# A change to a kernel

A Trainium2 kernel in raw Bass. Each change is traced through the code before it is run; then its result is given, and at the end why.

## The inputs

From the reference program:

~~~python
kernel_name = 'mk_macaron_d1_jaxref_r8_df00b2'
~~~

The reference program's inputs, by name, type and shape:

~~~text
L0_attn_x: float32 [4, 512, 128]
L0_attn_Wq: float32 [128, 128]
L0_attn_Wk: float32 [128, 128]
L0_attn_Wv: float32 [128, 128]
L0_ffn_ln1_g: float32 [128]
L0_ffn_ln1_b: float32 [128]
L0_ffn_ln2_g: float32 [128]
L0_ffn_ln2_b: float32 [128]
L0_ffn_wq: float32 [128, 128]
L0_ffn_bq: float32 [128]
L0_ffn_wk: float32 [128, 128]
L0_ffn_bk: float32 [128]
L0_ffn_wv: float32 [128, 128]
L0_ffn_bv: float32 [128]
L0_ffn_wo: float32 [128, 128]
L0_ffn_bo: float32 [128]
L0_ffn_gate_w: float32 [128, 8]
L0_ffn_gate_b: float32 [8]
L0_ffn_w1: float32 [8, 128, 512]
L0_ffn_b1: float32 [8, 512]
L0_ffn_w2: float32 [8, 512, 128]
L0_ffn_b2: float32 [8, 128]
~~~

## The kernel

This version passes the check below. Parts that the changes do not touch are left out, as marked.

~~~python
from contextlib import ExitStack
import numpy as np
import concourse.bass as bass
from concourse import mybir
F32 = mybir.dt.float32
BF16 = mybir.dt.bfloat16
I32 = mybir.dt.int32
U32 = mybir.dt.uint32
ALU = mybir.AluOpType
ACT = mybir.ActivationFunctionType
AX = mybir.AxisListType
P = 128
B, T = 4, 512
TT = T // P
NT = B * TT
NH, HD = 16, 8
E, F = 8, 512
FC = F // P
# ... lines 19 to 22 left out
Q_PART = (0, 0, 0, 1, 1, 2)
K_PART = (0, 1, 2, 0, 1, 0)
RUNS = ((0, 3), (3, 2), (5, 1))
STACK = len(Q_PART) * HD
# ... lines 27 to 45 stand in the diff
              (("x", 0), ("u", 0), ("x", 1), ("u", 1), ("x", 2), ("x", 3), ("u", 2), ("u", 3)))
NEXT = {(2, 2): 0, (3, 0): 1, (3, 2): 2, (3, 3): 3, (4, 2): 4}
PREPARED = len(NEXT)
def stat_number(layer, rows, b):
    n = layer * 4 * B + 1
# ... lines 51 to 56 stand in the diff
    def add(self, ins, by=1):
        ins.then_inc(self.sem, by)
        self.n += by
        return ins
# ... lines 61 to 64 left out
    def leave(self, rounds):
        assert self.n - self.start == self.per, (self.n - self.start, self.per)
        self.n = self.start + rounds * self.per
# ... lines 68 to 109 left out
def program(nc, x, params, experts, out):
    with ExitStack() as ctx:
        def sb(name, shape, dt=F32):
            return ctx.enter_context(nc.sbuf_tensor(name, shape, dt))
        def sem(name):
            return ctx.enter_context(nc.semaphore(name))
# ... lines 116 to 122 stand in the diff
        N = sb("N", [P, NT, P])
        Nb = sb("Nb", [P, 2, TT, P])
        Y = sb("Y", [P, NT, P])
        stats = sb("stats", [P, NT, 6])
        mv = sb("mv", [P, NT, 2])
# ... lines 128 to 131 left out
        rest = sb("rest", [P, 2, 2, T])
# ... lines 133 to 148 left out
        yt = sb("yt", [P, DEEP, P])
        xt = sb("xt", [P, DEEP, P])
        xT = [sb(f"xT{i}", [P, P]) for i in range(2)]
        mid = [sb(f"mid{i}", [P, FC, P]) for i in range(2)]
# ... lines 153 to 164 left out
        nt = sb("nt", [P, E])
        nti = sb("nti", [P, E], I32)
        lowers = sb("lowers", [P, E, E])
        first = sb("first", [P, E])
        slotf = sb("slotf", [P, NT])
# ... lines 170 to 184 stand in the diff
        AT_pT, AT_q, AT_k = ([flat[:, i * T:(i + 1) * T] for i in (a, a + 1)] for a in (8, 10, 12))
        AT_v = [N[:, b * TT:(b + 1) * TT, :].rearrange("p t d -> p (t d)") for b in range(B)]
        hT2 = Pb[:, 6:8, :, :].rearrange("p a b t -> p (a b) t")
# ... lines 188 to 190 left out
        PS = ctx.enter_context(nc.psum_tensor("PS", [P, 8, T], F32))
        def pr(name, rows=P):
            a, b = _AT[name]
            return par[0:rows, a:b]
        S = {n: sem(n) for n in (
            "x_loaded0", "x_loaded1", "x_loaded2", "x_loaded3", "loaded", "x_stored",
            "q_clear", "v_ones", "ones_ready", "k_ones", "setup_done", "dve_step", "pool_step",
            "stat_done", "rstd_ready", "rows_ready", "hT_filled", "hT_ready", "qkv_filled", "v_read",
# ... lines 199 to 204 left out
            "w_loaded0", "w_loaded1", "w_loaded2", "w_loaded3", "w_loaded4", "w_loaded5", "xt_loaded0", "xt_loaded1", "xt_loaded2", "xt_loaded3", "xt_loaded4", "xt_loaded5", "xt_full", "xT_ready", "mid_full", "mid_ready", "y_full", "y_ready",
            "y_stored0", "y_stored1", "y_stored2", "y_stored3", "y_stored4", "y_stored5", "yt_free",
# ... lines 207 to 209 left out
        def link(eng, tally, ins):
            tally.add(ins)
            eng.wait_ge(tally.sem, tally.now())
# ... lines 213 to 216 left out
        def _(sp):
            def load_x(b):
                sp.dma_start(X[:, b * TT:(b + 1) * TT, :],
                             x[b * T:(b + 1) * T, :].rearrange("(t p) d -> p t d", p=P)).then_inc(S[f"x_loaded{b}"], 16)
            load_x(0)
            sp.dma_start(par[:, :], params).then_inc(S["loaded"], 16)
            for b in range(1, B):
                load_x(b)
            sp.wait_ge(S["ones_ready"], 1)
            for i in range(2):
                sp.dma_start(Ks[i][SROWS:SROWS + PARTS, :, :],
                             onesb[0:PARTS, :].unsqueeze(1).to_broadcast([PARTS, NH // 2, T])).then_inc(S["k_ones"], 16)
            def load_stacks(i, b):
                for r in range(2):
                    for src, to in ((q_dram, Qs[i][r * STACK:(r + 1) * STACK, r::2, :]), (k_dram, Ks[i][r * STACK:(r + 1) * STACK, :, :])):
                        v = src[bass.ds(b, 1), :, :, :].rearrange("o (s r) m t -> m s (o r) t", r=2)[:, :, r, :]
                        sp.dma_start(to, v).then_inc(S[f"qk_loaded{i}"], 16)
                sp.dma_start(Vs[i][:, :, :, :].rearrange("p c h w -> p (c h w)"),
                             Vall[:, bass.ds(b, 1), :].rearrange("p o w -> p (o w)")).then_inc(S[f"v_loaded{i}"], 16)
            def load_max(n, buf, i, h0):
                sp.wait_ge(S["maxT_ready"], n)
                for p in range(PARTS):
                    sp.dma_start(Qs[i][SROWS + p:SROWS + p + 1, h0:h0 + GROUP, :],
                                 MT[p * GROUP:(p + 1) * GROUP, buf, :]).then_inc(S["max_loaded"], 16)
            def load_weights(j, i, through=None):
                e = sp.value_load(owni[0:1, bass.ds(j, 1)], min_val=0, max_val=E - 1)
                if through is not None:
                    sp.wait_ge(S["y_ready"], through)
                sp.dma_start(W[i], experts[bass.ds(e, 1), :, :].rearrange("o p w -> p (o w)")).then_inc(S[f"w_loaded{i}"], 16)
            for layer in range(2):
                for b in range(B):
                    n = layer * B + b
                    for part in range(PARTS):
                        for j, dst in ((0, q_dram), (1, k_dram)):
                            if part < 2:
                                sp.wait_ge(S[("firsts_ready", "mids_ready")[part]], 2 * n + 1 + j)
                            else:
                                sp.wait_ge(S[("q_parts", "k_parts")[j]], n + 1)
                            g, count = RUNS[part if j == 0 else PARTS - 1 - part]
                            to = dst[b, :, :, :].rearrange("h (d g) t -> (h d) g t", d=HD)[:, g:g + count, :]
                            src = parts[:, b % 2, j, Q_PART[g]:Q_PART[g] + 1, :].to_broadcast([P, count, T]) if j == 0 else \
                                parts[:, b % 2, j, 0:count, :]
                            sp.dma_start(to, src).then_inc(S[f"parts_stored{b % 2}"], 16)
                    if b == 0:
                        sp.wait_ge(S["parts_stored0"], STORED * (2 * layer + 1))
                        sp.wait_ge(S["v_read"], layer * B + 1)
                        if layer == 0:
                            sp.wait_ge(S["q_clear"], 1)
                        else:
                            sp.wait_ge(S["ring_full"], layer * (PRO + 2 * PER))
                        load_stacks(0, 0)
                for i in range(2):
                    sp.wait_ge(S[f"parts_stored{i}"], STORED * 2 * (layer + 1))
                sp.wait_ge(S["v_read"], B * (layer + 1))
                mt = layer * (1 + 2 * 2 * GROUPS)
                load_max(mt + 1, 0, 0, 0)
                if layer == 0:
                    sp.wait_ge(S["q_clear"], 2)
                with sp.Fori(0, 2) as it:
                    for k in range(2 * GROUPS):
                        if k == 0:
                            sp.wait_ge(S["pv_done"], it * (4 * GROUPS) + (2 + layer * 8 * GROUPS))
                            load_stacks(1, it * 2 + 1)
                        if k == GROUPS:
                            sp.wait_ge(S["pv_done"], it * (4 * GROUPS) + (2 + 2 * GROUPS + layer * 8 * GROUPS))
# ... lines 282 to 284 left out
                sp.wait_ge(S["max_loaded"], 16 * PARTS * (1 + 4 * GROUPS) * (layer + 1))
                for b in range(B):
                    sp.wait_ge(S["n_ready"], layer * B + b + 1)
                    sp.dma_start(n_dram[b * T:(b + 1) * T, :].rearrange("(t p) d -> p t d", p=P),
                                 N[:, b * TT:(b + 1) * TT, :]).then_inc(S["n_stored"], 16)
# ... lines 290 to 301 stand in the diff
            for b in range(B):
                sp.wait_ge(S["ffn_done"], B + b + 1)
                sp.dma_start(out[b * T:(b + 1) * T, :].rearrange("(t p) d -> p t d", p=P),
                             X[:, b * TT:(b + 1) * TT, :]).then_inc(S["x_stored"], 16)
            sp.wait_ge(S["x_stored"], 16 * B)
        @block.gpsimd
        def _(pool):
# ... lines 309 to 312 left out
            def inverse_deviations(layer, rows, b, shifted=False):
                t = slice(b * TT, (b + 1) * TT)
                n = stat_number(layer, rows, b)
                pool.wait_ge(S["stat_done"], n)
                if shifted:
                    step.add(nc.gpsimd.tensor_scalar(shift[:, t], mv[:, t, 0], -1.0, None, ALU.mult))
                link(pool, step, nc.gpsimd.tensor_scalar(rstd[:, t, 0], mv[:, t, 1], EPS, 1.0, ALU.add, ALU.mult))
                power = nc.gpsimd.tensor_tensor(rstd[:, t, 0], rstd[:, t, 0], nhalf[:, t], ALU.pow)
                if shifted:
                    link(pool, step, power)
                    power = nc.gpsimd.tensor_tensor(shift[:, t], shift[:, t], rstd[:, t, 0], ALU.mult)
                power.then_inc(S["rstd_ready"], 1)
            def last_part(layer, b):
                n = layer * B + b
                pool.wait_ge(S["mids_ready"], 2 * n + 2)
                nc.gpsimd.tensor_tensor(parts[:, b % 2, 1, 2, :], rest[:, b % 2, 1, :], parts[:, b % 2, 1, 1, :],
                                        ALU.subtract).then_inc(S["k_parts"], 1)
            def split_max(buf, ring_read):
                m, part = M[:, buf, :, :], Mp[:, buf, :, :, :]
                pool.wait_ge(S["ring_read"], ring_read)
                link(pool, step, nc.gpsimd.tensor_tensor(part[:, :, 0, :], m, zero[:, :, :], ALU.add))
                link(pool, step, nc.gpsimd.tensor_tensor(Mr[:, :, :], m, part[:, :, 0, :], ALU.subtract))
# ... lines 335 to 341 stand in the diff
                    inverse_deviations(layer, rows, b, shifted=(rows == "u"))
                for b in range(B - 1):
                    last_part(layer, b)
# ... lines 345 to 349 left out
                with pool.Fori(0, 2) as it:
                    step.enter(it, 2 * GROUPS * 3)
                    for k in range(2 * GROUPS):
                        n_read = DVE_READ[("max",) + lookahead(k - 1, 7, 1)] if k else 0
                        split_max((k + 1) % 2, it * DPER + (read0 + DPRO + n_read))
                step.leave(2)
# ... lines 356 to 374 stand in the diff
                                                 yt[:, j % DEEP, :], None).then_inc(S[f"y_stored{j % DEEP}"], 16)
                    if j >= BEHIND:
                        freed(layer, j - BEHIND)
                for j in range(TILES - BEHIND, TILES):
# ... lines 379 to 383 left out
        def _(pe):
            ident = pr("ident")
            mm = nc.tensor.matmul
            pe.wait_ge(S["loaded"], 16)
            pe.wait_ge(S["setup_done"], 1)
            def stage_prep(layer):
                for b in range(B):
                    n = layer * B + b
                    pe.wait_ge(S["rows_ready"], n + 1)
                    for c in range(TT):
                        last = nc.tensor.transpose(PS[:, 2, c * P:(c + 1) * P], Nb[:, b % 2, c, :], ident)
# ... lines 395 to 398 left out
                    for j, w in enumerate(("wq", "wk")):
                        mm(PS[:, 3 + j, :], pr(w), hT[:, b % 2, :], start=True, stop=True).then_inc(S["qkv_filled"], 1)
                    if b:
                        pe.wait_ge(S["v_read"], n)
                    for c in range(TT):
                        last = mm(PS[:, 5, c * P:(c + 1) * P], hT[:, b % 2, c * P:(c + 1) * P], pr("wv"), start=True, stop=True)
                    last.then_inc(S["qkv_filled"], 1)
                    if layer == 0 and b == 0:
                        pe.wait_ge(S["gates_ready"], 1)
                        mm(PS[:, 7, 0:E], pr("ones"), gateW[:, :], start=True, stop=True)
                        mm(PS[:, 7, E:2 * E], xT[0][:, :], pr("gate_w"), start=True, stop=True).then_inc(S["gates_full"], 1)
# ... lines 410 to 413 left out
            def max_scores(slot_, i, h, c):
                return mm(PS[:, slot_, :], Qs[i][0:SROWS, h, c * P:(c + 1) * P], Ks[i][0:SROWS, h // 2, :],
# ... lines 416 to 440 left out
            def stage_heads(layer):
# ... lines 442 to 448 left out
                with pe.Fori(0, 2) as it:
# ... lines 450 to 462 left out
                    def values(k, kc):
# ... lines 464 to 466 left out
                        for j in range(GROUP):
                            h = (k % GROUPS) * GROUP + j
                            last = mm(PS[32 * j:32 * j + VW, 6, :], Vs[i][:, kc, h, :],
# ... lines 470 to 472 left out
                    def head_rows(k):
                        s = fill(("oT", k))
                        pe.wait_ge(S["o_read"], it * (2 * GROUPS) + (layer * 4 * GROUPS + k + 1))
                        for c in range(TT):
                            last = nc.tensor.transpose(PS[:, s, c * P:(c + 1) * P], oS[:, k % 2, c * P:(c + 1) * P], ident)
                        last.then_inc(S["ring_full"], 1)
                    def outputs_T(i):
                        s = fill(("OT", i))
                        pe.wait_ge(S["ring_read"], it * DPER + (read0 + DPRO + DVE_READ["oT", GROUPS * (i + 1) - 1]))
                        for c in range(TT):
                            last = nc.tensor.transpose(PS[:, s, c * P:(c + 1) * P], O[:, c, :], ident)
                        last.then_inc(S["ring_full"], 1)
                    def project(i):
                        s = fill(("wo", i))
                        pe.wait_ge(S["ring_read"], it * DPER + (read0 + DPRO + DVE_READ["OT", i]))
                        for c in range(TT):
                            last = mm(PS[:, s, c * P:(c + 1) * P], OT[:, c * P:(c + 1) * P], pr("wo"), start=True, stop=True)
                        last.then_inc(S["ring_full"], 1)
                    for k in range(2 * GROUPS):
# ... lines 492 to 495 left out
                        for u in range(8):
# ... lines 497 to 499 left out
                            for y in range(2):
                                kc = 2 * half + y
                                last = mm(PS[:, 2 + 2 * (u % 2) + y, :], Ks[i][0:SROWS + PARTS, h // 2, kc * P:(kc + 1) * P],
# ... lines 503 to 538 left out
            def logits(layer, b):
                pe.wait_ge(S["hT2_ready"], layer * B + b + 1)
                for c in range(TT):
                    t = b * TT + c
                    last = mm(PS[:, 4, t * E:(t + 1) * E], hT2[:, b, c * P:(c + 1) * P], gateW[:, :], start=True, stop=True)
                last.then_inc(S["logits_full"], 1)
            def stage_routing(layer):
                pe.wait_ge(S["u_ready"], layer + 1)
                for b in range(B):
                    for c in range(TT):
                        last = nc.tensor.transpose(PS[:, b, c * P:(c + 1) * P], U[:, b * TT + c, :], ident)
# ... lines 550 to 555 left out
                mm(full, allb[:, :], hot[:, NT:NT + 1, :].to_broadcast([P, NT + 1, E]), start=True, stop=False)
                for t in range(NT):
                    mm(PS[:, 7, (t + 1) * E:(NT + 1) * E], allb[:, :], hot[:, t:t + 1, :].to_broadcast([P, NT - t, E]),
                       start=False, stop=False)
                mm(full, beforeb[:, :], hot[:, :, :].rearrange("p t e -> p (t e)"), start=False, stop=True).then_inc(S["ranks_full"], 1)
                for b in range(B):
                    pe.wait_ge(S["places_ready"], layer * B + b + 1)
# ... lines 563 to 600 stand in the diff
                    if c == 0:
                        pe.wait_ge(S["a_rows"], b + 1)
                        if b:
                            pe.wait_ge(S["a_qk_read"], 2 * b)
                        for t in range(TT):
                            last = nc.tensor.transpose(PS[:, 0, t * P:(t + 1) * P], Nb[:, b % 2, t, :], ident)
                        last.then_inc(S["a_hT_filled"], 1)
                    elif c == 1:
# ... lines 609 to 611 left out
                        mm(PS[:, 1, :], pr("aq"), hb, start=True, stop=True).then_inc(S["a_qkv_full"], 1)
                    elif c == 2:
                        mm(PS[:, 0, :], pr("ak"), hb, start=True, stop=True).then_inc(S["a_qkv_full"], 1)
                    else:
                        pe.wait_ge(S["a_qk_read"], 2 * b + 1)
                        for t in range(TT):
                            last = mm(PS[:, 1, t * P:(t + 1) * P], hb[:, t * P:(t + 1) * P], pr("av"), start=True, stop=True)
                        last.then_inc(S["a_qkv_full"], 1)
                def scores(b, c):
# ... lines 621 to 625 left out
                    mm(PS[:, 3 + c % 2, 0:w], AT_q[b % 2][:, c * P:w], AT_k[b % 2][:, 0:w],
# ... lines 627 to 632 left out
                def turn(b, c):
                    pe.wait_ge(S["a_exp"], b * TT + c + 1)
                    if b * TT + c >= 2:
                        turned_read((b * TT + c - 2) // TT, (c - 2) % TT)
                    for kc in range(c + 1):
                        last = nc.tensor.transpose(PS[:, 5 + c % 2, kc * P:(kc + 1) * P], AT_p[b % 2][:, c, kc * P:(kc + 1) * P], ident)
                    last.then_inc(S["a_pT_full"], 1)
                def sums(b, c):
# ... lines 641 to 645 left out
                    for kc in range(c + 1):
                        last = mm(PS[:, SUMS[b % 2], c * P:(c + 1) * P], AT_pT[c % 2][:, kc * P:(kc + 1) * P],
# ... lines 648 to 652 left out
                for s in range(B + 1):
                    for c in range(TT):
                        if s < B:
                            scores(s, c)
                        if s:
                            turn(s - 1, c)
# ... lines 659 to 673 left out
        def _(act):
            activation = nc.scalar.activation
            act.wait_ge(S["loaded"], 16)
            activation(amx[:, 0, 0:1], pr("row"), ACT.Exp, scale=-1.0)
            act.wait_ge(S["setup_done"], 1)
            def stage_prep(layer):
                def rows(b):
                    act.wait_ge(S["rstd_ready"], stat_number(layer, "u", b))
                    if b >= 2:
                        act.wait_ge(S["hT_filled"], layer * B + b - 1)
                    for c in range(TT):
                        t = b * TT + c
                        last = activation(Nb[:, b % 2, c, :], U[:, t, :], ACT.Identity, bias=shift[:, t:t + 1], scale=rstd[:, t, :])
                    last.then_inc(S["rows_ready"], 1)
                def turned(b):
                    act.wait_ge(S["hT_filled"], layer * B + b + 1)
                    activation(hT[:, b % 2, :], PS[:, 2, :], ACT.Identity, bias=pr("b1"), scale=pr("g1")).then_inc(S["hT_ready"], 1)
                def firsts(b):
# ... lines 692 to 694 left out
                    for j, bias in ((0, "bq"), (1, "bk")):
                        act.wait_ge(S["qkv_filled"], 3 * n + 1 + j)
                        activation(parts[:, b % 2, j, 0, :], PS[:, 3 + j, :], ACT.Identity, bias=pr(bias)).then_inc(S["firsts_ready"], 1)
                def mids(b):
                    for j in range(2):
                        act.wait_ge(S["rests_ready"], 2 * (layer * B + b) + j + 1)
                        activation(parts[:, b % 2, j, 1, :], rest[:, b % 2, j, :], ACT.Copy).then_inc(S["mids_ready"], 1)
                rows(0)
                turned(0)
                rows(1)
                firsts(0)
                for b in range(1, B):
                    turned(b)
                    mids(b - 1)
                    if b < B - 1:
                        rows(b + 1)
                    firsts(b)
                mids(B - 1)
            def stage_heads(layer):
# ... lines 714 to 716 left out
                with act.Fori(0, 2) as it:
# ... lines 718 to 723 left out
                    for k in range(2 * GROUPS):
                        for u in range(8):
# ... lines 726 to 729 left out
                            activation(Pb[:, u, :, :], PS[:, 2 + 2 * (u % 2):4 + 2 * (u % 2), :], ACT.Exp,
                                       scale=float(HD) ** -0.5).then_inc(S["exp_done"], 1)
# ... lines 732 to 737 left out
                    read_heads(2 * GROUPS - 1)
            def stage_routing(layer):
                for b in range(B):
# ... lines 741 to 753 stand in the diff
                        act.wait_ge(S["a_hT_filled"], b + 1)
                        activation(hT[:, b % 2, :], PS[:, 0, :], ACT.Copy).then_inc(S["a_hT_ready"], 1)
                        return
                    act.wait_ge(S["a_qkv_full"], b * 3 + c)
                    if c == 1:
                        activation(AT_q[b % 2], PS[:, 1, :], ACT.Copy, scale=float(P) ** -0.5).then_inc(S["a_qk_read"], 1)
# ... lines 760 to 765 left out
                for s in range(B + 1):
                    for c in range(TT):
                        if s < B:
                            w = (c + 1) * P
                            act.wait_ge(S["a_max"], s * TT + c + 1)
                            activation(AT_p[s % 2][:, c, 0:w], PS[:, 3 + c % 2, 0:w], ACT.Exp, bias=amx[:, s % 2, c:c + 1],
# ... lines 772 to 785 left out
        def _(dve):
# ... lines 787 to 791 left out
            def setup():
                dve.wait_ge(S["loaded"], 16)
                link(dve, step, v.tensor_copy(identb[:, :], pr("ident")))
                v.tensor_scalar(gateW[:, :], pr("gate_w"), pr("g2"), None, ALU.mult)
                link(dve, step, v.tensor_scalar(xT[0][:, :], pr("ones"), pr("b2"), None, ALU.mult))
                dve.sem_inc(S["gates_ready"], 1)
                v.tensor_copy(beforeb[:, :], pr("before"))
                v.memset(allb[:, :], 1.0)
                link(dve, step, v.memset(hot[:, NT, :], 0.0))
                for name, n in (("pv_done", 2), ("exp_done", 2), ("y_ready", 2),
                                ("yt_free", DEEP), ("setup_done", 1)):
                    dve.sem_inc(S[name], n)
            def statistics(layer, rows, b, src):
                for t in range(b * TT, (b + 1) * TT):
                    step.add(v.bn_stats(stats[:, t, :], src[:, t, :]))
# ... lines 807 to 809 left out
                last.then_inc(S["stat_done"], 1)
            def normalise(layer, rows, b, dst, src):
                dve.wait_ge(S["rstd_ready"], stat_number(layer, rows, b))
                for c in range(TT):
                    t = b * TT + c
                    last = v.tensor_scalar(dst[:, c, :], src[:, t, :], mv[:, t, 0:1], rstd[:, t, :], ALU.subtract, ALU.mult)
                return last
            def prep_statistics(layer, i):
                rows, b = PREP_ORDER[layer][i]
                if rows == "x":
# ... lines 820 to 825 left out
            def stage_prep(layer):
                def rests(b):
                    n = layer * B + b
                    for j, bias in ((0, "bq"), (1, "bk")):
                        dve.wait_ge(S["firsts_ready"], 2 * n + j + 1)
                        v.scalar_tensor_tensor(rest[:, b % 2, j, :], PS[:, 3 + j, :], pr(bias), parts[:, b % 2, j, 0, :],
                                               ALU.add, ALU.subtract).then_inc(S["rests_ready"], 1)
                    dve.wait_ge(S["qkv_filled"], 3 * n + 3)
                    Vb = Vall[:, b, :].rearrange("p (c h w) -> p c h w", h=NH, w=VW)
                    v.tensor_tensor(Vb[:, :, :, 0:HD], PS[:, 5, :].rearrange("p (c h d) -> p c h d", c=TT, d=HD),
                                    pr("bv").rearrange("p (h d) -> p h d", d=HD).unsqueeze(1).to_broadcast([P, TT, NH, HD]),
                                    ALU.add).then_inc(S["v_read"], 1)
                def thirds(b):
                    n = layer * B + b
                    dve.wait_ge(S["mids_ready"], 2 * n + 1)
                    v.tensor_tensor(parts[:, b % 2, 0, 2, :], rest[:, b % 2, 0, :], parts[:, b % 2, 0, 1, :],
# ... lines 842 to 849 left out
                for b in range(B):
# ... lines 851 to 854 left out
                    if layer == 0 and b == 1:
                        dve.wait_ge(S["gates_full"], 1)
                        v.tensor_copy(gateC[:, 0, :], PS[:, 7, 0:E])
                        v.tensor_tensor(gateB[:, 0, :], PS[:, 7, E:2 * E], pr("gate_b"), ALU.add).then_inc(S["gates_read"], 1)
# ... lines 859 to 869 left out
            def stage_heads(layer):
                start = layer * (PRO + 2 * PER)
                read0 = layer * (DPRO + 2 * DPER)
                with dve.Fori(0, 2) as it:
# ... lines 874 to 879 left out
                    def normalise_heads(k):
# ... lines 881 to 884 left out
                        v.tensor_tensor(O[:, :, h0:h0 + GROUP * HD].rearrange("p c (j d) -> p c j d", d=HD),
                                        bank[:, :, :, 0:HD], rden[:, :, :, :].to_broadcast([P, TT, GROUP, HD]),
                                        ALU.mult).then_inc(S["ring_read"], 1)
# ... lines 888 to 890 left out
                    def project(i):
                        s = filled(("wo", i))
                        Ub = U[:, bass.ds((it * 2 + i) * TT, TT), :]
                        bo = pr("bo").unsqueeze(1).to_broadcast([P, TT, P])
                        v.tensor_tensor(tmp[:, :, :], PS[:, s, :].rearrange("p (c d) -> p c d", d=P), bo, ALU.add)\
                            .then_inc(S["ring_read"], 1)
                        dve.wait_ge(S["ring_read"], it * DPER + (read0 + DPRO + DVE_READ["wo", i]))
                        link(dve, step, v.tensor_tensor(Ub, Ub, tmp[:, :, :], ALU.add))
# ... lines 899 to 919 left out
                step.leave(2)
            def stage_routing(layer):
                dve.wait_ge(S["ring_read"], (layer + 1) * (DPRO + 2 * DPER))
# ... lines 923 to 934 stand in the diff
                link(dve, step, v.tensor_reduce(mx[:, :, 0], L[:, :, :], AX.X, ALU.max))
                link(dve, step, v.tensor_tensor(L2[:, :, :], L[:, :, :], mx[:, :, :].to_broadcast(each), ALU.is_equal))
# ... lines 937 to 942 stand in the diff
                link(dve, step, v.tensor_copy(nt[:, :], nti[:, :]))
                link(dve, step, v.tensor_tensor(lowers[:, :, :], nt[:, :].unsqueeze(1).to_broadcast([P, E, E]),
                                                pr("first").rearrange("p (a b) -> p a b", b=E), ALU.mult))
                link(dve, step, v.tensor_reduce(first[:, :], lowers[:, :, :], AX.X, ALU.add))
                link(dve, step, v.tensor_tensor(src[:, :, :], rank, first[:, :].unsqueeze(1).to_broadcast(each), ALU.add))
                link(dve, step, v.tensor_tensor(src[:, :, :], src[:, :, :], hot[:, 0:NT, :], ALU.mult))
                link(dve, step, v.tensor_reduce(slotf[:, :], src[:, :, :], AX.X, ALU.add))
# ... lines 950 to 957 stand in the diff
                    t = slice(b * TT, (b + 1) * TT)
# ... lines 959 to 995 stand in the diff
            def finish_ffn(layer, b):
                dve.wait_ge(S[f"y_loaded{b}"], 16 * (layer + 1))
                t = slice(b * TT, (b + 1) * TT)
                add_half(X[:, t, :], Y[:, t, :]).then_inc(S["ffn_done"], 1)
            def stage_attention():
# ... lines 1001 to 1004 left out
                def rows(b):
                    if b >= 2:
                        dve.wait_ge(S["a_hT_filled"], b - 1)
                    normalise(0, "attn", b, Nb[:, b % 2, :, :], X).then_inc(S["a_rows"], 1)
                def maxima(b, c):
# ... lines 1010 to 1012 left out
                    link(dve, step, v.tensor_tensor(bank[:, w - P:w], bank[:, w - P:w], pr("causal"), ALU.add))
                    v.tensor_reduce(amx[:, b % 2, c:c + 1], bank[:, 0:w], AX.X, ALU.max, negate=True).then_inc(S["a_max"], 1)
                def turned(b, c):
                    w = (c + 1) * P
                    dve.wait_ge(S["a_pT_full"], b * TT + c + 1)
                    v.tensor_copy(AT_pT[c % 2][:, 0:w], PS[:, 5 + c % 2, 0:w]).then_inc(S["a_pT_read"], 1)
                def add_up(b):
# ... lines 1020 to 1022 left out
                    v.tensor_tensor(tmp[:, :, :], PS[:, SUMS[b % 2], :].rearrange("p (c d) -> p c d", d=P),
                                    arec[:, :, :].to_broadcast([P, TT, P]), ALU.mult).then_inc(S["a_o_read"], 1)
                    dve.wait_ge(S["a_o_read"], b + 1)
                    link(dve, step, v.tensor_tensor(X[:, t, :], X[:, t, :], tmp[:, :, :], ALU.add))
                updated(0)
                updated(1)
                rows(0)
                updated(2)
                rows(1)
                updated(3)
                for s in range(B + 1):
                    for c in range(TT):
                        if s < B:
                            maxima(s, c)
                        if s and c < TT - 1:
                            turned(s - 1, c)
# ... lines 1039 to 1042 left out
                    if s < 2:
                        rows(s + 2)
# ... lines 1045 to 1054 left out
def kernel(**inputs):
    import concourse.bacc as bacc
    from concourse.bass_utils import run_bass_kernel_spmd as run
    a = {k.removeprefix("L0_"): np.asarray(v) for k, v in inputs.items()}
    cols = {n: np.zeros((P, hi - lo), np.float32) for n, (lo, hi) in _AT.items()}
    for n in ("wq", "wk", "wv", "wo", "gate_w"):
        cols[n] = a["ffn_" + n]
    for n, m in (("aq", "attn_Wq"), ("ak", "attn_Wk"), ("av", "attn_Wv")):
        cols[n] = a[m]
    for n in ("bv", "bo", "gate_b"):
        cols[n] = np.broadcast_to(a["ffn_" + n][None, :], cols[n].shape)
    for n, m in (("g1", "ln1_g"), ("b1", "ln1_b"), ("g2", "ln2_g"), ("b2", "ln2_b"), ("bq", "bq"), ("bk", "bk")):
        cols[n] = a["ffn_" + m][:, None]
    i, j = np.arange(P)[:, None], np.arange(P)[None, :]
    cols["ident"] = (i == j).astype(np.float32)
    cols["before"] = (i < j).astype(np.float32)
# ... lines 1071 to 1079 stand in the diff
    cols["first"] = np.broadcast_to(earlier.reshape(1, E * E).astype(np.float32), (P, E * E))
    params = np.ascontiguousarray(np.concatenate([cols[n] for n in _AT], axis=1))
    experts = np.ascontiguousarray(np.concatenate([
        a["ffn_w1"],
        a["ffn_w2"].reshape(E, FC, P, P).transpose(0, 2, 1, 3).reshape(E, P, FC * P),
        a["ffn_b1"].reshape(E, FC, P).transpose(0, 2, 1),
        np.broadcast_to(a["ffn_b2"][:, None, :], (E, P, P)),
    ], axis=2))
    arrays = {"x": np.ascontiguousarray(a["attn_x"].reshape(B * T, P)), "params": params, "experts": experts}
    nc = bacc.Bacc("TRN2", target_bir_lowering=False, num_devices=1)
    aps = [nc.dram_tensor(n, v.shape, F32, kind="ExternalInput").ap() for n, v in arrays.items()]
    out = nc.dram_tensor("out", (B * T, P), F32, kind="ExternalOutput").ap()
# ... lines 1092 to 1094 left out
~~~

## The check

Each version is built for the chip and then run in the instruction-level simulator with its race detector on. The run must end, and the outputs must be finite and agree with the reference within bounds. A version can fail by a data race, a semaphore race, a deadlock, NaN or inf, wrong values, a read of memory that it has not written, or a refusal by the build. The simulator fills memory that was never written with NaN and refuses most reads of bytes that still belong to an earlier tile. The race detector takes semaphore waits and drains, with what follows from them, as order. Queue order serves between TensorE's matmuls and transposes, except in the row-tile case below; on another engine it does not order a compute instruction's write after an earlier compute instruction's read, whatever the distance. It also counts as data races, when nothing orders them, two engines on one PSUM bank and 32-partition quadrant, reads included; two matmuls from different row tiles of one tiling mode into one bank and quadrant; and two Pool instructions in which different Q7 cores both read or both write the same 16 partitions, the cores being counted from each operand's start partition. A wait on an engine's compute instruction covers its earlier compute instructions. Most reads of SBUF or PSUM bytes last written under another tensor's name are refused, padding included.

## Change 1, to the kernel above

~~~diff
--- before.py
+++ after.py
@@ -27,19 +27,20 @@
 SROWS = 2 * STACK
 VW = HD + 1
 TILES = NT + E - 1
-TILES += TILES % 2
+COLS = TILES + TILES % 2
 LDQK = 4
 STORED = 2 * len(RUNS) * 16
 _AT, _W = {}, 0
 for _name, _n in (("ident", P), ("wq", P), ("wk", P), ("wv", P), ("wo", P), ("aq", P), ("ak", P), ("av", P),
                   ("bv", P), ("bo", P), ("causal", P), ("before", P), ("ones", P), ("gate_w", E), ("gate_b", E),
-                  ("g1", 1), ("b1", 1), ("g2", 1), ("b2", 1), ("bq", 1), ("bk", 1), ("iota", E), ("tile", TILES),
-                  ("place", P), ("back", NT), ("row", 1), ("slot", TILES), ("first", E * E)):
+                  ("g1", 1), ("b1", 1), ("g2", 1), ("b2", 1), ("bq", 1), ("bk", 1), ("iota", E), ("tile", COLS),
+                  ("place", P), ("back", NT), ("row", 1), ("slot", COLS), ("first", E * E)):
     _AT[_name] = (_W, _W + _n)
     _W += _n
 PARAMS = _W
 DEEP = 6
 SUMS = (2, 7)
+LOOPS, REST = divmod(TILES - 1, DEEP)
 BEHIND = 3
 EW = F + FC * P + FC + P
 PREP_ORDER = ((("x", 0), ("x", 1), ("u", 0), ("x", 2), ("u", 1), ("x", 3), ("u", 2), ("u", 3)),
@@ -51,6 +52,10 @@
     if rows in ("x", "u"):
         return n + PREP_ORDER[layer].index((rows, b))
     return n + {"ffn": 2, "attn": 3}[rows] * B + b
+def uses(i):
+    return len(range(i % DEEP, TILES, DEEP))
+def filled_by(layer, it, i):
+    return it * 16 + 16 * (layer * uses(i) + i // DEEP + 1)
 class Tally:
     def __init__(self, sem):
         self.sem, self.n, self.base, self.per = sem, 0, None, 0
@@ -116,7 +121,7 @@
         q_dram = nc.dram_tensor("q_stacks", (B, NH, STACK, T), BF16).ap()
         k_dram = nc.dram_tensor("k_stacks", (B, NH, STACK, T), BF16).ap()
         n_dram = nc.dram_tensor("expert_in", (NT * P, P), F32).ap()
-        y_dram = nc.dram_tensor("expert_out", ((NT + TILES) * P, P), F32).ap()
+        y_dram = nc.dram_tensor("expert_out", ((NT + COLS) * P, P), F32).ap()
         par = sb("par", [P, PARAMS])
         X = sb("X", [P, NT, P])
         U = sb("U", [P, NT, P])
@@ -170,15 +175,15 @@
         tilei = sb("tilei", [P, NT], I32)
         tilef = sb("tilef", [P, NT, 1])
         placef = sb("placef", [P, NT, 1])
-        isTile = sb("isTile", [P, NT, TILES], BF16)
-        inTile = sb("inTile", [P, NT, 2, TILES], BF16)
+        isTile = sb("isTile", [P, NT, COLS], BF16)
+        inTile = sb("inTile", [P, NT, 2, COLS], BF16)
         atPlace = sb("atPlace", [P, NT, P], BF16)
-        toks = sb("toks", [P, TILES])
-        tok_in = sb("tok_in", [P, TILES], U32)
-        tok_out = sb("tok_out", [P, TILES], U32)
-        owner = sb("owner", [P, TILES, E])
-        ownf = sb("ownf", [P, TILES])
-        owni = sb("owni", [P, TILES], I32)
+        toks = sb("toks", [P, COLS])
+        tok_in = sb("tok_in", [P, COLS], U32)
+        tok_out = sb("tok_out", [P, COLS], U32)
+        owner = sb("owner", [P, COLS, E])
+        ownf = sb("ownf", [P, COLS])
+        owni = sb("owni", [P, COLS], I32)
         flat = Pb[:, :, :, :].rearrange("p a b t -> p (a b t)")
         W = [flat[:, i * EW:(i + 1) * EW] for i in range(DEEP)]
         AT_p = [flat[:, i * TT * T:(i + 1) * TT * T].rearrange("p (c t) -> p c t", t=T) for i in range(2)]
@@ -290,12 +295,16 @@
                 sp.wait_ge(S["owners_ready"], layer + 1)
                 for i in range(DEEP):
                     load_weights(i, i)
-                rounds = TILES // DEEP
-                with sp.Fori(0, rounds - 1) as it:
+                def reload(it, i):
+                    load_weights(it * DEEP + (DEEP + i), i, it * DEEP + (2 + layer * TILES + i + 1))
+                again, rest = divmod(TILES - DEEP, DEEP)
+                with sp.Fori(0, again) as it:
                     for i in range(DEEP):
-                        load_weights(it * DEEP + (DEEP + i), i, it * DEEP + (2 + layer * TILES + i + 1))
+                        reload(it, i)
+                for i in range(rest):
+                    reload(again, i)
                 for i in range(DEEP):
-                    sp.wait_ge(S[f"y_stored{i}"], 16 * rounds * (layer + 1))
+                    sp.wait_ge(S[f"y_stored{i}"], 16 * uses(i) * (layer + 1))
                 for b in range(B):
                     sp.dma_start(Y[:, b * TT:(b + 1) * TT, :],
                                  y_dram[b * T:(b + 1) * T, :].rearrange("(t p) d -> p t d", p=P)).then_inc(S[f"y_loaded{b}"], 16)
@@ -335,7 +344,7 @@
                 link(pool, step, nc.gpsimd.tensor_tensor(part[:, :, 1, :], Mr[:, :, :], zero[:, :, :], ALU.add))
                 nc.gpsimd.tensor_tensor(part[:, :, 2, :], Mr[:, :, :], part[:, :, 1, :], ALU.subtract).then_inc(S["max_split"], 1)
             def freed(layer, j):
-                pool.wait_ge(S[f"y_stored{j % DEEP}"], 16 * (TILES // DEEP * layer + j // DEEP + 1))
+                pool.wait_ge(S[f"y_stored{j % DEEP}"], filled_by(layer, 0, j))
                 pool.sem_inc(S["yt_free"], 1)
             for layer in range(2):
                 for rows, b in PREP_ORDER[layer]:
@@ -356,19 +365,18 @@
                 for b in range(B):
                     inverse_deviations(layer, "ffn", b)
                 pool.wait_ge(S["tiles_ready"], layer + 1)
-                nc.gpsimd.tensor_tensor(inTile[:, :, 0, :], isTile[:, :, :], pr("back").unsqueeze(2).to_broadcast([P, NT, TILES]),
+                nc.gpsimd.tensor_tensor(inTile[:, :, 0, :], isTile[:, :, :], pr("back").unsqueeze(2).to_broadcast([P, NT, COLS]),
                                         ALU.mult).then_inc(S["pool_places"], 1)
                 pool.wait_ge(S["tokens_ready"], layer + 1)
                 pool.wait_ge(S["n_stored"], 16 * B * (layer + 1))
                 def fetch(j):
-                    k = j % TILES
                     nc.gpsimd.indirect_dma_start(xt[:, j % DEEP, :], None, n_dram,
-                                                 bass.IndirectOffsetOnAxis(tok_in[:, k:k + 1], 0)).then_inc(S[f"xt_loaded{j % DEEP}"], 16)
+                                                 bass.IndirectOffsetOnAxis(tok_in[:, j:j + 1], 0)).then_inc(S[f"xt_loaded{j % DEEP}"], 16)
                 for j in range(DEEP):
                     fetch(j)
                 for j in range(TILES):
-                    if j + DEEP <= TILES:
-                        pool.wait_ge(S["xt_full"], layer * (TILES + 1) + j + 1)
+                    if j + DEEP < TILES:
+                        pool.wait_ge(S["xt_full"], layer * TILES + j + 1)
                         fetch(j + DEEP)
                     pool.wait_ge(S["y_ready"], 2 + layer * TILES + j + 1)
                     nc.gpsimd.indirect_dma_start(y_dram, bass.IndirectOffsetOnAxis(tok_out[:, j:j + 1], 0),
@@ -563,38 +571,42 @@
                     if b == 0:
                         pe.wait_ge(S["pool_places"], layer + 1)
                     for t in range(b * TT, (b + 1) * TT):
-                        last = mm(PS[:, 6, 0:2 * TILES], atPlace[:, t, :], inTile[:, t, :, :].rearrange("p a j -> p (a j)"),
+                        last = mm(PS[:, 6, 0:2 * COLS], atPlace[:, t, :], inTile[:, t, :, :].rearrange("p a j -> p (a j)"),
                                   start=(t == 0), stop=(t == NT - 1))
                 last.then_inc(S["tokens_full"], 1)
             def stage_experts(layer):
-                done, rounds = layer * TILES, TILES // DEEP
-                turns = layer * (TILES + 1)
-                def turn(i, n):
-                    pe.wait_ge(S[f"xt_loaded{i}"], n)
-                    nc.tensor.transpose(PS[:, i % 2, 0:P], xt[:, i, :], ident).then_inc(S["xt_full"], 1)
-                turn(0, 16 * (layer * (rounds + 1) + 1))
-                with pe.Fori(0, rounds) as it:
-                    def result(i):
-                        pe.wait_ge(S["y_ready"], it * DEEP + (done + i + 1))
-                        pe.wait_ge(S["mid_ready"], it * DEEP + (done + i + 1))
-                        for c in range(FC):
-                            last = mm(PS[:, 4 + i % 2, 0:P], mid[i % 2][:, c, :], W[i][:, F + c * P:F + (c + 1) * P],
-                                      start=(c == 0), stop=(c == FC - 1))
-                        last.then_inc(S["y_full"], 1)
-                    for i in range(DEEP):
-                        if i < DEEP - 1:
-                            turn(i + 1, it * 16 + 16 * (layer * rounds + 1))
-                        else:
-                            turn(0, it * 16 + 16 * (layer * (rounds + 1) + 2))
-                        pe.wait_ge(S[f"w_loaded{i}"], it * 16 + (layer * rounds * 16 + 16))
-                        pe.wait_ge(S["xT_ready"], it * DEEP + (turns + i + 1))
-                        for c in range(FC):
-                            last = mm(PS[:, 2 + i % 2, c * P:(c + 1) * P], W[i][:, c * P:(c + 1) * P], xT[i % 2][:, :],
-                                      start=True, stop=True)
-                        last.then_inc(S["mid_full"], 1)
-                        if i:
-                            result(i - 1)
-                    result(DEEP - 1)
+                done = layer * TILES
+                def turn(it, i):
+                    pe.wait_ge(S[f"xt_loaded{i % DEEP}"], filled_by(layer, it, i))
+                    nc.tensor.transpose(PS[:, i % 2, 0:P], xt[:, i % DEEP, :], ident).then_inc(S["xt_full"], 1)
+                def hidden(it, i):
+                    pe.wait_ge(S[f"w_loaded{i % DEEP}"], filled_by(layer, it, i))
+                    pe.wait_ge(S["xT_ready"], it * DEEP + (done + i + 1))
+                    for c in range(FC):
+                        last = mm(PS[:, 2 + i % 2, c * P:(c + 1) * P], W[i % DEEP][:, c * P:(c + 1) * P], xT[i % 2][:, :],
+                                  start=True, stop=True)
+                    last.then_inc(S["mid_full"], 1)
+                def result(it, i):
+                    pe.wait_ge(S["y_ready"], it * DEEP + (done + i + 1))
+                    pe.wait_ge(S["mid_ready"], it * DEEP + (done + i + 1))
+                    for c in range(FC):
+                        last = mm(PS[:, 4 + i % 2, 0:P], mid[i % 2][:, c, :], W[i % DEEP][:, F + c * P:F + (c + 1) * P],
+                                  start=(c == 0), stop=(c == FC - 1))
+                    last.then_inc(S["y_full"], 1)
+                turn(0, 0)
+                turn(0, 1)
+                hidden(0, 0)
+                with pe.Fori(0, LOOPS) as it:
+                    for i in range(1, DEEP + 1):
+                        turn(it, i + 1)
+                        hidden(it, i)
+                        result(it, i - 1)
+                for i in range(1, REST + 1):
+                    if i < REST:
+                        turn(LOOPS, i + 1)
+                    hidden(LOOPS, i)
+                    result(LOOPS, i - 1)
+                result(LOOPS, REST)
             def stage_attention():
                 def front(b, c):
                     hb = hT[:, b % 2, :]
@@ -741,13 +753,18 @@
                     act.wait_ge(S["hT2_filled"], layer * B + b + 1)
                     activation(hT2[:, b, :], PS[:, b, :], ACT.Copy).then_inc(S["hT2_ready"], 1)
             def stage_experts(layer):
-                with act.Fori(0, TILES // DEEP) as it:
-                    for i in range(DEEP):
-                        act.wait_ge(S["mid_full"], it * DEEP + (layer * TILES + i + 1))
-                        for c in range(FC):
-                            last = activation(mid[i % 2][:, c, :], PS[:, 2 + i % 2, c * P:(c + 1) * P], ACT.Relu,
-                                              bias=W[i][:, 2 * F + c:2 * F + c + 1])
-                        last.then_inc(S["mid_ready"], 1)
+                def rectify(it, i):
+                    act.wait_ge(S["mid_full"], it * DEEP + (layer * TILES + i + 1))
+                    for c in range(FC):
+                        last = activation(mid[i % 2][:, c, :], PS[:, 2 + i % 2, c * P:(c + 1) * P], ACT.Relu,
+                                          bias=W[i % DEEP][:, 2 * F + c:2 * F + c + 1])
+                    last.then_inc(S["mid_ready"], 1)
+                rectify(0, 0)
+                with act.Fori(0, LOOPS) as it:
+                    for i in range(1, DEEP + 1):
+                        rectify(it, i)
+                for i in range(1, REST + 1):
+                    rectify(LOOPS, i)
             def stage_attention():
                 def front(b, c):
                     if c == 0:
@@ -923,12 +940,16 @@
                 dve.sem_inc(S["u_ready"], 1)
                 for b in range(B):
                     statistics(layer, "ffn", b, U)
-                for b in range(B):
+                def rows(b):
                     normalise(layer, "ffn", b, N[:, b * TT:(b + 1) * TT, :], U).then_inc(S["n_ready"], 1)
+                rows(0)
                 each = [P, NT, E]
                 io = pr("iota").unsqueeze(1).to_broadcast(each)
+                dve.wait_ge(S["stat_done"], stat_number(layer, "ffn", B - 1))
                 link(dve, step, v.tensor_tensor(L2[:, :, :], mv[:, :, 0:1].to_broadcast(each), gateC[:, :, :].to_broadcast(each), ALU.mult))
+                rows(1)
                 dve.wait_ge(S["logits_full"], B * (layer + 1))
+                dve.wait_ge(S["rstd_ready"], stat_number(layer, "ffn", B - 1))
                 link(dve, step, v.tensor_tensor(L[:, :, :], PS[:, 4, 0:NT * E].rearrange("p (t e) -> p t e", e=E), L2[:, :, :], ALU.subtract))
                 link(dve, step, v.tensor_tensor(L[:, :, :], L[:, :, :], rstd[:, :, :].to_broadcast(each), ALU.mult))
                 link(dve, step, v.tensor_tensor(L[:, :, :], L[:, :, :], gateB[:, :, :].to_broadcast(each), ALU.add))
@@ -937,6 +958,8 @@
                 link(dve, step, v.tensor_tensor(L[:, :, :], L2[:, :, :], io, ALU.mult))
                 link(dve, step, v.tensor_reduce(mx[:, :, 0], L[:, :, :], AX.X, ALU.min))
                 v.tensor_tensor(hot[:, 0:NT, :], io, mx[:, :, :].to_broadcast(each), ALU.is_equal).then_inc(S["hot_ready"], 1)
+                for b in range(2, B):
+                    rows(b)
                 dve.wait_ge(S["ranks_full"], layer + 1)
                 rank = PS[:, 7, 0:NT * E].rearrange("p (t e) -> p t e", e=E)
                 link(dve, step, v.tensor_scalar(nti[:, :], PS[:, 7, NT * E:(NT + 1) * E], 1.0 / P, (P - 1.0) / P - 0.498, ALU.mult, ALU.add))
@@ -950,8 +973,8 @@
                 link(dve, step, v.tensor_scalar(tilei[:, :], slotf[:, :], 1.0 / P, -0.498, ALU.mult, ALU.add))
                 link(dve, step, v.tensor_copy(tilef[:, :, 0], tilei[:, :]))
                 step.add(v.scalar_tensor_tensor(placef[:, :, 0], tilef[:, :, 0], -float(P), slotf[:, :], ALU.mult, ALU.add))
-                link(dve, step, v.tensor_tensor(isTile[:, :, :], pr("tile").unsqueeze(1).to_broadcast([P, NT, TILES]),
-                                                tilef[:, :, :].to_broadcast([P, NT, TILES]), ALU.is_equal))
+                link(dve, step, v.tensor_tensor(isTile[:, :, :], pr("tile").unsqueeze(1).to_broadcast([P, NT, COLS]),
+                                                tilef[:, :, :].to_broadcast([P, NT, COLS]), ALU.is_equal))
                 dve.sem_inc(S["tiles_ready"], 1)
                 v.tensor_scalar(inTile[:, :, 1, :], isTile[:, :, :], pr("row"), None, ALU.mult)
                 for b in range(B):
@@ -959,37 +982,41 @@
                     v.tensor_tensor(atPlace[:, t, :], pr("place").unsqueeze(1).to_broadcast([P, TT, P]),
                                     placef[:, t, :].to_broadcast([P, TT, P]), ALU.is_equal).then_inc(S["places_ready"], 1)
                 link(dve, step, v.scalar_tensor_tensor(nt[:, :], first[:, :], 1.0 / P, nt[:, :], ALU.mult, ALU.add))
-                link(dve, step, v.tensor_tensor(owner[:, :, :], pr("tile").unsqueeze(2).to_broadcast([P, TILES, E]),
-                                                nt[:, :].unsqueeze(1).to_broadcast([P, TILES, E]), ALU.is_ge))
+                link(dve, step, v.tensor_tensor(owner[:, :, :], pr("tile").unsqueeze(2).to_broadcast([P, COLS, E]),
+                                                nt[:, :].unsqueeze(1).to_broadcast([P, COLS, E]), ALU.is_ge))
                 link(dve, step, v.tensor_reduce(ownf[:, :], owner[:, :, :], AX.X, ALU.add))
                 v.tensor_scalar(owni[:, :], ownf[:, :], float(E - 1), None, ALU.min).then_inc(S["owners_ready"], 1)
                 dve.wait_ge(S["tokens_full"], layer + 1)
                 dve.wait_ge(S["owners_ready"], layer + 1)
-                link(dve, step, v.tensor_scalar(toks[:, :], PS[:, 6, 0:TILES], float(P), float(NT * P), ALU.mult, ALU.add))
-                link(dve, step, v.tensor_tensor(toks[:, :], toks[:, :], PS[:, 6, TILES:2 * TILES], ALU.add))
+                link(dve, step, v.tensor_scalar(toks[:, :], PS[:, 6, 0:COLS], float(P), float(NT * P), ALU.mult, ALU.add))
+                link(dve, step, v.tensor_tensor(toks[:, :], toks[:, :], PS[:, 6, COLS:2 * COLS], ALU.add))
                 step.add(v.tensor_scalar(tok_in[:, :], toks[:, :], float(NT * P - 1), None, ALU.min))
                 link(dve, step, v.scalar_tensor_tensor(ownf[:, :], toks[:, :], float(NT * P), pr("slot"), ALU.is_equal, ALU.mult))
                 v.tensor_tensor(tok_out[:, :], toks[:, :], ownf[:, :], ALU.add).then_inc(S["tokens_ready"], 1)
             def stage_experts(layer):
-                done, rounds = layer * TILES, TILES // DEEP
+                done = layer * TILES
                 for b in range(B):
                     t = slice(b * TT, (b + 1) * TT)
                     add_half(X[:, t, :], U[:, t, :])
-                def turned(i, n):
-                    dve.wait_ge(S["xt_full"], n)
+                def turned(it, i):
+                    dve.wait_ge(S["xt_full"], it * DEEP + (done + i + 1))
                     v.tensor_scalar(xT[i % 2][:, :], PS[:, i % 2, 0:P], pr("g2"), pr("b2"), ALU.mult, ALU.add).then_inc(S["xT_ready"], 1)
-                turns = layer * (TILES + 1)
-                turned(0, turns + 1)
-                with dve.Fori(0, rounds) as it:
-                    def result(i):
-                        dve.wait_ge(S["yt_free"], it * DEEP + (done + i + 1))
-                        dve.wait_ge(S["y_full"], it * DEEP + (done + i + 1))
-                        v.tensor_tensor(yt[:, i, :], PS[:, 4 + i % 2, 0:P], W[i][:, 2 * F + FC:EW], ALU.add).then_inc(S["y_ready"], 1)
-                    for i in range(DEEP):
-                        turned((i + 1) % DEEP, it * DEEP + (turns + i + 2))
-                        if i:
-                            result(i - 1)
-                    result(DEEP - 1)
+                def result(it, i):
+                    dve.wait_ge(S["yt_free"], it * DEEP + (done + i + 1))
+                    dve.wait_ge(S["y_full"], it * DEEP + (done + i + 1))
+                    v.tensor_tensor(yt[:, i % DEEP, :], PS[:, 4 + i % 2, 0:P], W[i % DEEP][:, 2 * F + FC:EW], ALU.add)\
+                        .then_inc(S["y_ready"], 1)
+                turned(0, 0)
+                turned(0, 1)
+                with dve.Fori(0, LOOPS) as it:
+                    for i in range(1, DEEP + 1):
+                        turned(it, i + 1)
+                        result(it, i - 1)
+                for i in range(1, REST + 1):
+                    if i < REST:
+                        turned(LOOPS, i + 1)
+                    result(LOOPS, i - 1)
+                result(LOOPS, REST)
             def add_half(dst, src):
                 return v.scalar_tensor_tensor(dst.rearrange("p t d -> p (t d)"), src.rearrange("p t d -> p (t d)"), 0.5,
                                               dst.rearrange("p t d -> p (t d)"), ALU.mult, ALU.add)
@@ -1071,9 +1098,9 @@
     cols["ones"] = np.ones((P, P), np.float32)
     cols["causal"] = np.where(j <= i, 0.0, -3e38).astype(np.float32)
     cols["iota"] = np.broadcast_to(np.arange(E, dtype=np.float32)[None, :] - E, (P, E))
-    cols["tile"] = np.broadcast_to(np.arange(TILES, dtype=np.float32)[None, :], (P, TILES))
+    cols["tile"] = np.broadcast_to(np.arange(COLS, dtype=np.float32)[None, :], (P, COLS))
     cols["place"] = np.broadcast_to(np.arange(P, dtype=np.float32)[None, :], (P, P))
-    cols["slot"] = (np.arange(TILES)[None, :] * P + i).astype(np.float32)
+    cols["slot"] = (np.arange(COLS)[None, :] * P + i).astype(np.float32)
     cols["back"] = np.broadcast_to(np.arange(NT, dtype=np.float32)[None, :] - NT, (P, NT))
     cols["row"] = i.astype(np.float32)
     earlier = (np.arange(E)[None, :] < np.arange(E)[:, None]) * float(P)
~~~

### Trace

1. The diff in order:
   - Constants: `COLS` is the padded count and `TILES` loses its padding. `LOOPS, REST`, `uses` and `filled_by` are new.
   - `y_dram`, `isTile`, `inTile`, `toks`, `tok_in`, `tok_out`, `owner`, `ownf` and `owni` are sized by COLS.
   - SP: the weight reload loop gets a tail, and the `y_stored` waits use `uses(i)`.
   - Pool: `freed` has a new count, `inTile` uses COLS, and the extra fetch and its `xt_full` count go.
   - PE: the token matmul width uses COLS. `stage_experts` is re-pipelined over banks 0-5.
   - ACT: `rectify` has a prologue, a loop and a tail.
   - DVE routing: `rows(b)` is split, with new waits on `stat_done` and `rstd_ready`.
   - DVE experts: same skew as PE.
   - Host: columns are sized by COLS.

2. Constants. NT = 16 and E = 8 give TILES = 23 and COLS = 24. `divmod(22, 6)` gives LOOPS = 3, REST = 4. `uses` is 4 for slots 0 to 4 and 3 for slot 5 (tiles 5, 11, 17). Are 23 tiles enough? The sum of ceil(n/128) is at most (2048 + 8·127)/128 = 23.94, so 23 at most. Buffer sizes and the parameter layout equal the old ones, because COLS equals the old TILES.

3. SP reload. `divmod(17, 6)` is (2, 5). The prologue loads tiles 0-5, the loop 6-17, the tail 18-22: 23 loads. Tile 6 goes to slot 0 and waits `y_ready >= 2+0+1`, the result of tile 0. Tile 22 goes to slot 4 and waits 2+12+4+1 = 19, which is tile 16 done, and tile 16 is slot 4's last user. In layer 1 the base is 2+23, matching the two seeds plus 23 increments. The local name `rest` hides the tensor `rest` only inside the SP function, whose printed lines do not use the tensor. The y_stored totals are 64 for slots 0-4 and 48 for slot 5, the number of stores per layer.

4. `filled_by`. Tile 7, called as (it=0, i=7): slot 1, 16·(1+1) = 32, its second fill. Tile 19 as (it=2, i=7): 32+32 = 64, its fourth. Tile 17 as (it=2, i=5): 32+16 = 48, third of slot 5. Tile 22 as (3, 4): 48+16 = 64. Layer 1, tile 5: 16·(3+0+1) = 64, one above layer 0's 48. The counts agree for `xt_loaded`, `w_loaded` and, with it = 0 and the whole tile number, `y_stored`. Each wait takes the full multiple of 16, and the next DMA on a slot's semaphore follows a wait that needed the previous one (`xt_full`, `y_ready` or `freed`), so no two fills mix.

5. Turn counts. PE turns 0 and 1, then 2-19 in the loop, then 20-22 in the tail: 23. Hidden: 0, 1-18, 19-22. Result: 0-17 in the loop, 18-21 in the tail, then `result(LOOPS, REST)` for 22. DVE has the same turned and result sequence; ACT rectifies 0, 1-18, 19-22. `xt_full`, `xT_ready`, `mid_full`, `mid_ready`, `y_full` and `y_ready` each rise 23 per layer, as `done = layer * TILES` says.

6. Does some bank or double buffer get overwritten early? PE step i is turn(i+1), hidden(i), result(i-1).
   - turn(i+1) writes the bank read by turned(i-1). hidden(i-1) waited `xT_ready` for that tile. At i = 1, bank 0: `hidden(0, 0)` waited `done+1`.
   - hidden(i) writes the bank of rectify(i-2). result(i-2), in the step before, waited `mid_ready`.
   - result(i-1) waits `y_ready >= done+i`, which with two seeds means tile i-3's bank was read.
   - xT: turned(i+1) waits the transpose of i+1, issued after hidden(i-1), its last reader. The check lets a wait cover earlier instructions of that engine.
   - mid: rectify(i) waits hidden(i), issued after result(i-2).
   Parity survives iterations because 6 is even; the tail starts at tile 18 plus i. ACT and DVE always work a different bank from PE's write. All closed.

7. Layer entry. Tile 22 and the next layer's tile 0 share parity 0, unlike before. In layer 1, turn(0) writes bank 0; by then banks 0-3 held U transposes whose ACT reads are waited through `hT2_ready`. Bank 4 held the logits, read by DVE before `hot_ready`; the printed rank matmuls read `hot`, and `ranks_full` and then `places_ready` from later DVE instructions lie between. xT and mid are rewritten after new PE increments that cover old reads. Closed.

8. Pool. The prologue fetches 0-5; j = 0..16 waits `xt_full >= 23·layer+j+1` and fetches j+6 up to 22. Tile j's slot is free after its transpose. Nothing indexes column 23. `yt_free`: tile n needs n+1; six seeds plus freed(n-6) give n+1. Layer 1's first wait of 24 is met early, since the total is 29, but `finish_ffn` has waited `y_loaded`, which follows every `y_stored`, so yt reads are over.

9. Can the new skew lock? Pool at j waits result j. PE result(j) needs turn(j+2) before it; that tile was fetched at iteration j-4. Hidden(j+1) needs weights released by tile j-5. DVE result(j) needs freed(j-6), done at iteration j-3. turned(i+1) waits a transpose that follows PE result(i-2), which needs only DVE result(i-4), already issued. No cycle, also in the tail, where `if i < REST` stops turn at 22 on both PE and DVE.

10. Routing on DVE. `L2` now reads mv before all rstd waits. Who orders the last mv write? `dve.wait_ge(S["stat_done"], stat_number(layer, "ffn", B - 1))`: layer 0 is 1+8+3 = 12, eight prep and four ffn increments; layer 1 is 28, with attention's four in between. The aggregate carries the increment. Pool only reads mv at that time.

11. `L` times rstd needs all four batches, while only rows(0) and rows(1) came first. The added `rstd_ready` wait, for B-1, stands before it. rows(2) and rows(3) each wait their own rstd, write N, and raise `n_ready` to 3 and 4 in order. Their readers are the SP stores, which wait `n_ready`. SP reaches `owners_ready` afterwards, and DVE does not depend on SP there. The read of `hot` afterwards is covered through `ranks_full`, which follows `hot_ready`. N's earlier stores were completed before `y_loaded`, and layer 0's attention reads of N precede layer 1.

12. W aliases the attention views. DVE's last bias read, W[4] at 5652-5780, overlaps `AT_q[1]` at 5632-6144. ACT writes that after `a_qkv_full`, which follows `a_rows`, raised by DVE after the last result. Closed.

13. Weighing: no fault was found. The riskiest access is the early mv read for `L2`, closed by the `stat_done` wait; next is slot 5's shorter fill count, closed by `uses(i)`. The forecast is a pass, with residual risk in unprinted lines.

Verdict before the run: it passes the check (chance of passing: 92 in 100).

### Result

The version passed the check.

## Why change 1 passed

A near version failed with a data race:

~~~text
RaceCondition: Single-core race (core 0)
READ(mv) without proper synchronization with prior op WRITE(mv) which is DVE instruction #468, but this READ is only synchronized with DVE instructions through #467.
Prior Instruction I-7394 : DVE BNStatsAggregate wait:S[dve_step]>=75 out=[dt.float32@mv_set+24:[[32, 128], [1, 2]]] in=[dt.float32@stats_set+72:[[96, 128], [1, 6]]] 
Current Instruction I-7403 : DVE TensorTensor out=[dt.float32@L2_set:[[128, 128], [1, 128]]] in=[dt.float32@mv_set:[[32, 128], [2, 16], [0, 8]], dt.float32@gateC_set:[[8, 128], [0, 16], [1, 8]]] op=AluOpType.mult  update:S[dve_step]++1
~~~

From that version to this one:

~~~diff
--- before.py
+++ after.py
@@ -946,7 +946,9 @@
                 each = [P, NT, E]
                 io = pr("iota").unsqueeze(1).to_broadcast(each)
+                dve.wait_ge(S["stat_done"], stat_number(layer, "ffn", B - 1))
                 link(dve, step, v.tensor_tensor(L2[:, :, :], mv[:, :, 0:1].to_broadcast(each), gateC[:, :, :].to_broadcast(each), ALU.mult))
                 rows(1)
                 dve.wait_ge(S["logits_full"], B * (layer + 1))
+                dve.wait_ge(S["rstd_ready"], stat_number(layer, "ffn", B - 1))
                 link(dve, step, v.tensor_tensor(L[:, :, :], PS[:, 4, 0:NT * E].rearrange("p (t e) -> p t e", e=E), L2[:, :, :], ALU.subtract))
                 link(dve, step, v.tensor_tensor(L[:, :, :], L[:, :, :], rstd[:, :, :].to_broadcast(each), ALU.mult))
~~~

The easiest place to break was the `L2` product. It reads `mv[:, :, 0:1]` for all 16 tiles, and it now runs after `rows(0)` alone. In the old kernel four `normalise` calls stood before it. The last one waited `rstd_ready` for batch 3, which Pool raises only after its own wait on `stat_done`. The change moves `rows(2)` and `rows(3)` behind `hot_ready` and so removes that cover.

`dve.wait_ge(S["stat_done"], stat_number(layer, "ffn", B - 1))` restores it, with count 12 in layer 0 and 28 in layer 1.

The near version lacks this line. Its message names the pair: the `BNStatsAggregate` writing `mv_set+24`, which is tile 12, the first of batch 3 (DVE #468), and the TensorTensor reading `mv_set`, which is synchronized only through #467.

The second added line, the `rstd_ready` wait for batch 3, stands before the product of `L` with all of `rstd`. The near version stopped before showing a fault there, so a race without that line is likely but not run.

The deciding rule comes from the message: DVE queue order does not cover a read after a write. The Trainium skill's VectorE page likewise says a same-engine read-after-write is not safe without a semaphore, though in its measurement one intervening DVE op also removed the staleness. Harm on a chip here is not run.

In the expert loop, the skewed waits recount correctly for 23 tiles.

The trace in hindsight. Step 10 decided it, with step 11 for `rstd`; both name the lines that the near version lacks. Two phrases are false. Step 10 says "before all rstd waits", but `rows(0)` has already waited for batch 0; the waits for batches 1 to 3 come later. Step 9 says "which needs only DVE result(i-4)", but PE `result` also waits `mid_ready`, hence ACT; that chain leads back to earlier work, so no cycle follows. Step 10's "The aggregate carries the increment" rests on left-out lines before `last.then_inc(S["stat_done"], 1)`. The recounts of 23 tiles, 19, 48, 64, 29 and 5652-5780 hold. The pass settles the step 9 doubt about a lock, for the simulator.

To carry over. When per-batch work is moved behind an instruction that reads all batches, check which of its waits covered that reader, and that a wait for the last batch still precedes each such read, even of data the same DVE wrote.
